# A change to a kernel

A Trainium2 kernel in raw Bass. Each change is traced through the code before it is run; then its result is given, and at the end why.

## The inputs

From the reference program:

~~~python
kernel_name = 'mk_conv_attn_hybrid_d2_conv_nchw512_r2_d289b2'
~~~

The reference program's inputs, by name, type and shape:

~~~text
x: float32 [8, 256, 32, 32]
L0_conv_norm_w: float32 [256]
L0_conv_norm_b: float32 [256]
L0_conv_qkv_w: float32 [768, 256]
L0_conv_qkv_b: float32 [768]
L0_conv_proj_w: float32 [256, 256]
L0_conv_proj_b: float32 [256]
L1_attn_W_K: float32 [256, 256]
L1_attn_b_K: float32 [256]
L1_attn_W_Q: float32 [256, 256]
L1_attn_b_Q: float32 [256]
L1_attn_W_V: float32 [256, 256]
L1_attn_b_V: float32 [256]
L1_attn_W_O: float32 [256, 256]
L1_attn_b_O: float32 [256]
L1_ffn_expert_sel: float32 [32, 256]
L1_ffn_keys: float32 [32, 256, 64]
L1_ffn_values: float32 [32, 64, 256]
~~~

## The kernel

This version passes the check below. Parts that the changes do not touch are left out, as marked.

~~~python
from contextlib import ExitStack
import numpy as np
import concourse.bass as bass
from concourse import mybir
ACT = mybir.ActivationFunctionType
ALU = mybir.AluOpType
AX_X = mybir.AxisListType.X
F32 = mybir.dt.float32
F32R = mybir.dt.float32r
BF16 = mybir.dt.bfloat16
P = 128
HALF = 512
HEADS_PER_GROUP = 4
MASKED = -1.0e30
def spread(main, side):
    out, done = [], 0
    for n, step in enumerate(main):
        out.append(step)
        upto = len(side) * (n + 1) // len(main)
        out += side[done:upto]
        done = upto
    return out
def rows_later(steps, by=2):
    out, held = [], []
    for s in steps:
        if s[0] == "row":
            held.append([s, by])
            continue
        out.append(s)
        for h in held:
            h[1] -= 1
        out += [h[0] for h in held if h[1] == 0]
        held = [h for h in held if h[1] > 0]
    return out + [h[0] for h in held]
class Steps:
    def __init__(self, tiles, halves, channel_tiles, expert_tiles):
        self.tiles, self.halves, self.groups, self.experts = tiles, halves, channel_tiles, expert_tiles
    def qk(self, st, g, halves=None):
        out = []
        for hf in range(self.halves) if halves is None else halves:
            out += [("qk", st, g, "q", hf), ("qk", st, g, "k", hf), ("stack", st, g, hf)]
        return out
    def v(self, st):
        return [("v", st, n) for n in range(self.tiles // 2)]
    def top(self, st, g, hf):
        per_half = self.tiles // self.halves
        key_halves = range(hf + 1) if st else range(self.halves)
        out = []
        for pr in range(HEADS_PER_GROUP // 2):
            for i in range(per_half * hf, per_half * (hf + 1)):
                out += [("top", st, g, pr, i, kh) for kh in key_halves]
            out += [("peak", st, g, pr, hf)] if len(key_halves) > 1 else []
            out += [("row", st, g, pr, hf)]
        return out
    def mix(self, st, g, hf, wide):
        last = self.tiles // self.halves * (hf + 1) if st else self.tiles
        return [("mix", st, g, hf, k, wide) for k in range(last)]
    def out(self, st, hf):
        return [("out", st, hf, ct) for ct in range(self.groups)]
    def first(self):
        return [("stats",), ("gn",), ("split", 0), ("split", 1)] + self.qk(0, 0) + self.v(0)[:2]
    def experts_of(self, tops):
        ups = [("up", hf, j) for hf in range(self.halves) for j in range(self.experts)]
        steps = spread(ups, tops) if tops else ups
        at = steps.index(("up", 0, self.experts - 1)) + 1
        behind = at + 2 if tops else at
        return steps[:at] + [("lower", 0)] + steps[at:behind] + [("down", 0)] + steps[behind:] + [("lower", 1)]
    def batch(self, experts):
        tops = rows_later(self.top(0, 0, 0) + self.top(0, 0, 1) + self.top(0, 1, 0) + self.top(0, 1, 1))
        if experts:
            steps = self.qk(0, 1, [0]) + [("logits",)] + self.v(0)[2:] + self.qk(0, 1, [1]) + [("inputs",)]
            steps += tops[:3] + [("turn",)] + tops[3:10] + self.experts_of(tops[10:])
        else:
            steps = self.v(0)[2:] + self.qk(0, 1) + tops
        a, b, c, d = (self.mix(0, g, hf, True) for hf in (0, 1) for g in (0, 1))
        steps += a[:1] + ([("down", 1)] if experts else []) + a[1:] + b[:1] + [("norm", 0, 0, 0), b[1], ("div", 0, 0, 0), b[2], ("fin", 0, 0, 0)] + b[3:]
        steps += c[:1] + [("norm", 0, 1, 0), c[1], ("div", 0, 1, 0), c[2], ("fin", 0, 1, 0), c[3]] + self.out(0, 0)
        steps += [c[4], ("lna", 0, 0), c[5], ("lnb", 0, 0), c[6], c[7], ("parts", 0)]
        steps += d[:1] + [("norm", 0, 0, 1), d[1]] + self.qk(1, 0, [0]) + [("div", 0, 0, 1), d[2], ("fin", 0, 0, 1)]
        t = rows_later(self.top(1, 0, 0))
        steps += d[3:5] + spread(d[5:8] + self.v(1)[:2], t)
        e, f, g, h = (self.mix(1, g, hf, hf == g) for hf in (0, 1) for g in (0, 1))
        t = rows_later(self.top(1, 1, 0))
        steps += e[:1] + [("norm", 0, 1, 1)] + self.qk(1, 1, [0]) + [("div", 0, 1, 1), e[1], e[2], ("fin", 0, 1, 1)]
        steps += [e[3]] + t[:3] + self.out(0, 1) + t[3:8] + [("lna", 0, 1)] + t[8:]
        steps += f[:1] + [("norm", 1, 0, 0), ("lnb", 0, 1), f[1], f[2], ("parts", 1), ("div", 1, 0, 0)]
        steps += self.qk(1, 0, [1]) + [("fin", 1, 0, 0)] + self.v(1)[2:]
        steps += spread([f[3]] + self.qk(1, 1, [1]), rows_later(self.top(1, 0, 1)))
        m = [g[1], ("div", 1, 1, 0), g[2], ("fin", 1, 1, 0)] + g[3:]
        t = rows_later(self.top(1, 1, 1))
        steps += g[:1] + [("norm", 1, 1, 0)] + spread(m[:-1], t[:-1]) + [m[-1], t[-1]]
        steps += h[:1] + [("norm", 1, 0, 1), h[1], ("div", 1, 0, 1), h[2], ("fin", 1, 0, 1), ("stats",), h[3]]
        steps += self.out(1, 0) + [("gn",), h[4], ("lna", 1, 0), h[5], ("split", 0), ("lnb", 1, 0), h[6], h[7]]
        steps += [("norm", 1, 1, 1), ("div", 1, 1, 1)] + self.qk(0, 0, [0]) + [("fin", 1, 1, 1)] + self.v(0)[:2]
        steps += self.out(1, 1)
        steps += [("split", 1), ("lna", 1, 1)] + self.qk(0, 0, [1]) + [("lnb", 1, 1)]
        return steps
    def last(self):
        return [("logits",), ("inputs",), ("turn",)] + self.experts_of([]) + [("down", 1)]
def added_up(s):
    return s[1] == 0 and s[3] == 0 and s[4] in (1, 2, 4, 5, 6)
LINKS = {"stats": 3, "gn": 8, "div": 2, "lna": 1, "lnb": 5, "logits": 5}
N_CONSTS = 15
def events(steps):
    kinds = {}
    def add(kind, key):
        kinds.setdefault(kind, {})[key] = len(kinds.get(kind, {})) + 1
    turn = {"one": 0, "two": 0}
    def use(bank, key):
        add(f"{bank}{turn[bank] % 2}", key)
        turn[bank] += 1
    for s in steps:
        kind = s[0]
        add(kind, s)
        if kind in ("gn", "qk", "v", "out", "lna", "lnb", "logits", "turn", "up"):
            use("one", s)
        if kind == "mix" and added_up(s):
            add("add", s)
        if kind == "mix":
            for n in range(2 if s[5] else HEADS_PER_GROUP):
                use("two" if s[5] else "one", s + (n,))
        if kind in ("top", "row"):
            use("two", s)
        if kind in ("norm", "down"):
            add("acc", s)
        if kind in ("split", "parts", "inputs"):
            add("acts", s)
        if kind == "stack":
            add(f"stacks{s[2]}{s[3]}", s[:3])
        for n in range(LINKS.get(kind, 0)):
            add("link", s + (n,))
    return kinds
def kernel_body(nc: bass.Bass, x, mats, vecs, norm_wb, sel_t, experts, out, w_dram):
    B, C, T = x.shape
    E = sel_t.shape[2]
    H = experts.shape[0] * P // E
    CT = C // P
    NH = T // HALF
    TT = T // P
    PH = HALF // P
    G = HEADS_PER_GROUP
    HD = P // G
    MID = 3 * HD
    ET = E * H // P
    EPT = P // H
    RING = 4
    SCALE = float(HD) ** -0.5
    NORM_GROUP = C // 32
    STACK = 16 * 3
    assert NH == 2 and ET * NH % RING == 0 and 4 * C == T
    plan = Steps(TT, NH, CT, ET)
    SECTIONS = {"first": plan.first(), "head": plan.batch(False), "body": plan.batch(True), "last": plan.last()}
    EVENTS = {name: events(steps) for name, steps in SECTIONS.items()}
    BEFORE = {"first": [], "head": ["first"], "body": ["first", "head"], "last": ["first", "head"]}
    class Section:
        def __init__(self, name, it=None):
            self.name, self.it = name, it
            self.steps, self.no = SECTIONS[name], EVENTS[name]
        def total(self, name, kind):
            return len(EVENTS[name].get(kind, {}))
        def value(self, kind, n, each=1):
            n += sum(self.total(b, kind) for b in BEFORE[self.name])
            if self.name == "body":
                return ((self.it - 1) * self.total("body", kind) + n) * each
            if self.name == "last":
                return ((B - 1) * self.total("body", kind) + n) * each
            return n * each
        def any(self, kind, n):
            value = n + sum(self.total(b, kind) for b in BEFORE[self.name])
            return value + ((B - 1) * self.total("body", kind) if self.name == "last" else 0) > 0
        def bank(self, u):
            return next((b, self.no[b][u]) for b in ("one0", "one1", "two0", "two1") if u in self.no.get(b, {}))
    def cols(st, i, kh):
        return min(HALF, P * (i + 1) - HALF * kh) if st else HALF
    def stacked_pairs(j):
        hi_hi, hi_lo, lo_hi = slice(0, 4, 2), slice(0, 4, 3), slice(1, 3, 1)
        return (hi_lo, hi_hi, lo_hi) if j % 2 else (hi_hi, hi_lo, lo_hi)
    def first(st, hf, k):
        return max(0, P * (k - PH * hf)) if st else 0
    def last_tile(st, hf):
        return (PH * (hf + 1) if st else TT) - 1
    def last_mix(sec, s):
        _, st, g, hf = s
        return next(m for m in sec.no["mix"] if m[1:5] == (st, g, hf, last_tile(st, hf)))
    def half(hf):
        return slice(HALF * hf, HALF * hf + HALF)
    with ExitStack() as ctx:
        def sb(name, shape, dt=F32):
            return ctx.enter_context(nc.sbuf_tensor(name, shape, dt))
        def sem(name):
            return ctx.enter_context(nc.semaphore(name))
# ... lines 192 to 195 left out
        sel_w = sb("sel_w", [P, CT, E])
        ident = sb("ident", [P, P])
        ident_bf = sb("ident_bf", [P, P], BF16)
        minus_bf = sb("minus_bf", [P, P], BF16)
        mask_qk = sb("mask_qk", [P, P], BF16)
        mask_kq = sb("mask_kq", [P, P], BF16)
        mean_w = sb("mean_w", [P, P])
        block_w = sb("block_w", [P, P])
        ones32 = sb("ones32", [P, HD])
        x_in = sb("x_in", [P, CT, T])
        x_res = sb("x_res", [P, CT, T])
        xt = sb("xt", [P, CT, HALF])
        xn = sb("xn", [P, CT, T])
        act_hi = sb("act_hi", [P, CT, T], F32R)
        act_lo = sb("act_lo", [P, CT, T], F32R)
        nat = sb("nat", [P, 4, T], F32R)
        stacks = sb("stacks", [P, 2, CT, G, T], F32R)
        q_st, k_st = stacks[:, 0, :, :, :], stacks[:, 1, :, :, :]
        v_sb = sb("v_sb", [P, TT, C])
        probs = sb("probs", [P, 2, G, HALF])
        squares = sb("squares", [P, CT, HALF])
        tops = sb("tops", [P, NH, G, TT], BF16)
        rsum = sb("rsum", [P, HALF])
        o_sb = sb("o_sb", [P, HALF])
        var_sb = sb("var_sb", [P, HALF])
        rstd = sb("rstd", [P, HALF])
        st6 = sb("st6", [P, CT, NH, 6])
        mv = sb("mv", [P, CT, 2])
        small = sb("small", [P, 8, CT, 2])
        expert_sb = sb("expert_sb", [P, RING, CT * P + C])
        pad_sel = sb("pad_sel", [P, TT, E + 8])
        top8 = sb("top8", [P, TT, 8])
        w_turn = sb("w_turn", [P, NH, P])
        rtmp = squares[:, 0, :]
# ... lines 230 to 238 left out
        ps_two = ctx.enter_context(nc.psum_tensor("ps_two", [P, 2, T], F32))
        ps_one = ctx.enter_context(nc.psum_tensor("ps_one", [P, 2, HALF], F32))
        ps_acc = ctx.enter_context(nc.psum_tensor("ps_acc", [P, 2, HALF], F32))
        passed = sem("passed")
        consts = sem("consts")
# ... lines 244 to 250 left out
        squared_read = sem("squared_read")
# ... lines 252 to 259 left out
        ln_root = sem("ln_root")
        xn_ready = sem("xn_ready")
# ... lines 262 to 267 left out
        row_ready = sem("row_ready")
        mixed = sem("mixed")
        added = sem("added")
        acc_read = sem("acc_read")
        out_read = sem("out_read")
        att_ready = sem("att_ready")
        att_hi = sem("att_hi")
        att_lo = sem("att_lo")
        squared = sem("squared")
        gates = sem("gates")
        gates_out = sem("gates_out")
        gate_in = [sem(f"gate_in{n}") for n in range(RING)]
        expert_in = [sem(f"expert_in{n}") for n in range(RING)]
        keys_up = sem("keys_up")
        keys_down = sem("keys_down")
        vals_up = sem("vals_up")
        vals_down = sem("vals_down")
        gated_up = sem("gated_up")
        gated_down = sem("gated_down")
        downed = sem("downed")
        stored = [sem(f"stored{hf}") for hf in range(NH)]
        def f(ap):
            return ap.bitcast(F32)
        def run(eng, emit):
            emit(Section("first"), None)
            emit(Section("head"), 0)
            with eng.Fori(1, B) as it:
                emit(Section("body", it), it)
            emit(Section("last"), B)
        block = ctx.enter_context(nc.Block())
        @block.sync
        def _(sp):
# ... lines 300 to 305 left out
            def emit(sec, it):
                def load_expert(m):
                    sp.dma_start(expert_sb[:, m % RING, :], experts[m % ET]).then_inc(expert_in[m % RING], 16)
                def load_gates(m):
                    hf, j = divmod(m, ET)
                    for n in range(EPT):
                        row = w_dram[EPT * j + n:EPT * j + n + 1, half(hf)]
                        sp.dma_start(gate_bc[H * n:H * n + H, m % RING, :],
                                     bass.AP(row.tensor, row.offset, [[0, H], [1, HALF]])
                                     ).then_inc(gate_in[m % RING], 16)
                def hold(semaphore, kind, n, each=1):
                    sp.wait_ge(semaphore, sec.value(kind, n, each))
                    sp.sem_inc(passed, 1)
                def read(u):
                    b, n = sec.bank(u)
                    hold(bank_read[b], b, n)
                for s in sec.steps:
# ... lines 323 to 334 left out
                    if s[0] == "stack":
# ... lines 336 to 344 left out
                        for j in range(G):
                            rows = slice(HD * j, HD * j + HD)
                            for quad, pair in enumerate(stacked_pairs(j)):
                                sp.dma_start(f(stacks[HD * quad:HD * quad + HD, :, g, j, half(hf)]),
                                             f(nat[rows, pair, half(hf)])).then_inc(stacked[g][hf][j], 16)
                    if s == ("out", 0, NH - 1, CT - 1):
                        read(s)
# ... lines 352 to 354 left out
                    if s[0] == "turn":
                        read(s)
                        for i in range(TT):
                            sp.dma_start(w_dram[:, P * i:P * i + P],
                                         w_turn[E * (i % PH):E * (i % PH) + E, i // PH, :]).then_inc(gates_out, 16)
                        hold(gates_out, "turn", sec.no["turn"][s], 16 * TT)
                        for m in range(RING):
                            load_gates(m)
                    if s[0] == "down":
# ... lines 364 to 366 left out
                        sp.dma_start(where.rearrange("a (k p) t -> p (a k) t", p=P)[:, :, half(hf)],
                                     x_res[:, :, half(hf)]).then_inc(stored[hf], 16)
            run(sp, emit)
            last = Section("last")
            sp.wait_ge(gates_out, last.value("turn", 1, 16 * TT))
            for hf in range(NH):
                sp.wait_ge(stored[hf], last.value("turn", 1, 16))
        @block.gpsimd
        def _(pool):
            pool.memset(ident[:], 0.0).then_inc(consts, 1)
            pool.memset(ident_bf[:], 0.0).then_inc(consts, 1)
            pool.memset(minus_bf[:], 0.0).then_inc(consts, 1)
            pool.memset(mask_qk[:], 0.0).then_inc(consts, 1)
            pool.memset(mask_kq[:], 0.0).then_inc(consts, 1)
            pool.memset(block_w[:], 1.0 / NORM_GROUP).then_inc(consts, 1)
            pool.memset(mean_w[:], 1.0 / C).then_inc(consts, 1)
            pool.memset(ones32[:], 1.0).then_inc(consts, 1)
            pool.wait_ge(consts, 8)
            for m, value in ((ident, 1.0), (ident_bf, 1.0), (minus_bf, -1.0)):
                pool.affine_select(out=m[:], in_=m[:], compare_op=ALU.not_equal, fill=value, base=0,
                                   pattern=[[-1, P]], channel_multiplier=1).then_inc(consts, 1)
            pool.affine_select(out=mask_qk[:], in_=mask_qk[:], compare_op=ALU.is_ge, fill=MASKED, base=0,
                               pattern=[[-1, P]], channel_multiplier=1).then_inc(consts, 1)
            pool.affine_select(out=mask_kq[:], in_=mask_kq[:], compare_op=ALU.is_ge, fill=MASKED, base=0,
                               pattern=[[1, P]], channel_multiplier=-1).then_inc(consts, 1)
            blocks = block_w[:].rearrange("p (n e) -> p n e", e=NORM_GROUP)
            pool.affine_select(out=blocks, in_=blocks, compare_op=ALU.is_ge, fill=0.0, base=0,
                               pattern=[[-NORM_GROUP, P // NORM_GROUP], [0, NORM_GROUP]],
                               channel_multiplier=1).then_inc(consts, 1)
            pool.wait_ge(consts, 14)
            pool.affine_select(out=blocks, in_=blocks, compare_op=ALU.is_ge, fill=0.0, base=NORM_GROUP - 1,
                               pattern=[[NORM_GROUP, P // NORM_GROUP], [0, NORM_GROUP]],
                               channel_multiplier=-1).then_inc(consts, 1)
            def emit(sec, it):
                def lower(m, upper_parts, parts, c, lowered):
                    pool.wait_ge(upper_parts, sec.value("up", m + 1))
                    pool.tensor_tensor(parts[:, 2 + m % 2, :], expert_sb[:, m % RING, c:c + C],
                                       f(parts[:, m % 2, :]), ALU.subtract).then_inc(lowered, 1)
                for s in sec.steps:
                    if s[0] == "inputs":
                        pool.wait_ge(acts_hi, sec.value("acts", sec.no["acts"][s]))
                        pool.tensor_tensor(act_lo[:, :, :], xn[:, :, :], f(act_hi[:, :, :]),
                                           ALU.subtract).then_inc(acts_lo, 1)
# ... lines 410 to 419 left out
        def _(pe):
            def split(acc, lhs, rhs, start, stop):
                (lh, ll), (rh, rl) = lhs, rhs
                pe.matmul(acc, lh, rh, start=start, stop=False)
                pe.matmul(acc, lh, rl, start=False, stop=False)
                return pe.matmul(acc, ll, rh, start=False, stop=stop)
            def parts(m, k, lo, hi):
                return w_hi[:, m, k, lo:hi], w_lo[:, m, k, lo:hi]
            def expert(both, m, n):
                return both[:, m % 2, P * n:P * n + P], both[:, 2 + m % 2, P * n:P * n + P]
            def acts(k, lo, hi):
                return act_hi[:, k, lo:hi], act_lo[:, k, lo:hi]
            def emit(sec, it):
                def bank(u):
                    b, n = sec.bank(u)
                    if sec.any(b, n - 1):
                        pe.wait_ge(bank_read[b], sec.value(b, n - 1))
                    return (ps_one if b[:3] == "one" else ps_two)[:, int(b[3]), :]
                def filled(mm, u):
                    mm.then_inc(bank_full[sec.bank(u)[0]], 1)
                def read(u):
                    b, n = sec.bank(u)
                    pe.wait_ge(bank_read[b], sec.value(b, n))
                def times_values(s):
# ... lines 444 to 448 left out
                    if k == 0:
                        if g == 0:
                            pe.wait_ge(v_ready, sec.value("v", sec.no["v"][("v", st, (last_tile(st, hf) - 1) // 2)]))
                        if sec.any("acc", sec.no["acc"][("norm", st, g, hf)] - 1):
                            pe.wait_ge(acc_read, sec.value("acc", sec.no["acc"][("norm", st, g, hf)] - 1))
                        if sec.any("norm", sec.no["norm"][("norm", st, g, hf)] - 1):
                            pe.wait_ge(out_read, sec.value("norm", sec.no["norm"][("norm", st, g, hf)] - 1))
                    for j in range(G):
                        c = P * g + HD * j
# ... lines 458 to 462 left out
                def sums(s):
# ... lines 464 to 467 left out
                        mm = pe.matmul(ps_acc[HD * j:HD * j + HD, 1, a:HALF], ones32[:],
                                       probs[:, sec.no["mix"][s] % 2, j, a:HALF],
                                       start=(k == 0), stop=last and (st == 1 or hf == 1))
                    if last and st == 0 and hf == 0:
                        pe.wait_ge(added, sec.value("add", sec.no["add"][("mix", st, g, hf, k - 1, wide)]))
                        for j in range(G):
                            mm = pe.matmul(ps_acc[HD * j:HD * j + HD, 1, :], ones32[:], psums[:, j, :],
                                           start=False, stop=True)
                    mm.then_inc(mixed, 1)
                def times_down(hf, j):
                    m = hf * ET + j
                    pe.wait_ge(gated_down, sec.value("up", m + 1))
                    pe.wait_ge(vals_down, sec.value("up", m + 1))
                    if j == 0:
                        pe.wait_ge(acc_read, sec.value("acc", sec.no["acc"][("down", hf)] - 1))
                    for ct in range(CT):
                        mm = split(ps_acc[:, ct, :], expert(vals_parts, m, ct), (gated_hi[:, m % 2, :], gated_lo[:, m % 2, :]),
                                   j == 0, j == ET - 1)
                    mm.then_inc(downed, 1)
                for s in sec.steps:
                    kind = s[0]
                    if kind == "gn":
                        pe.wait_ge(gn_stats, sec.value("gn", sec.no["gn"][s]))
                        filled(pe.matmul(bank(s)[:, 0:2 * CT], block_w[:],
                                         small[:, 0, :, :].rearrange("p k s -> p (k s)"),
# ... lines 493 to 578 left out
                        acc = bank(s)
                        for k in range(CT):
                            mm = split(acc, parts(4 * st + 3, k, P * ct, P * ct + P),
                                       acts(k, HALF * hf, HALF * hf + HALF), k == 0, k == CT - 1)
                        filled(mm, s)
                    elif kind == "lna":
                        _, ln, hf = s
                        for ct in range(CT):
                            read(("out", ln, hf, ct))
                        acc = bank(s)
                        for k in range(CT):
                            mm = pe.matmul(acc, mean_w[:], x_res[:, k, half(hf)], start=(k == 0), stop=(k == CT - 1))
                        filled(mm, s)
                    elif kind == "lnb":
                        pe.wait_ge(squared, sec.value("lnb", sec.no["lnb"][s]))
                        acc = bank(s)
                        for k in range(CT):
                            mm = pe.matmul(acc, mean_w[:], squares[:, k, :], start=(k == 0), stop=(k == CT - 1))
                        filled(mm, s)
                    elif kind == "logits":
                        pe.wait_ge(xn_ready, sec.value("lnb", 0))
                        acc = bank(s)
                        for i in range(TT):
                            for k in range(CT):
                                mm = pe.matmul(acc[:, E * i:E * i + E], xn[:, k, P * i:P * i + P], sel_w[:, k, :],
                                               start=(k == 0), stop=(k == CT - 1))
                        filled(mm, s)
                    elif kind == "turn":
                        pe.wait_ge(gates, sec.value("logits", 1))
                        acc = bank(s)
                        for hf in range(NH):
# ... lines 610 to 613 left out
                    elif kind == "up":
                        _, hf, j = s
                        m = hf * ET + j
                        if m == 0:
                            pe.wait_ge(acts_lo, sec.value("acts", sec.no["acts"][("inputs",)]))
                        pe.wait_ge(keys_down, sec.value("up", m + 1))
                        acc = bank(s)
                        for k in range(CT):
# ... lines 622 to 625 left out
                    elif kind == "down":
                        times_down(s[1], ET - 2)
                        times_down(s[1], ET - 1)
            pe.wait_ge(consts, N_CONSTS)
            pe.wait_ge(fills, 2)
            pe.wait_ge(weights_hi, 1)
# ... lines 632 to 634 left out
        def _(act):
# ... lines 636 to 640 left out
            def emit(sec, it):
                def full(u):
                    b, n = sec.bank(u)
                    act.wait_ge(bank_full[b], sec.value(b, n))
                    return (ps_one if b[:3] == "one" else ps_two)[:, int(b[3]), :]
                def read(u):
                    b, n = sec.bank(u)
                    act.wait_ge(bank_read[b], sec.value(b, n))
                def done(ins, u):
                    ins.then_inc(bank_read[sec.bank(u)[0]], 1)
                def logarithms():
                    return sec.value("gn", gn_seen) + sec.value("lnb", lnb_seen) + sec.value("div", div_seen)
                def inverse_root(out_, var, ready):
                    act.activation(out_, var, ACT.Ln).then_inc(logged, 1)
                    act.wait_ge(logged, logarithms())
                    act.activation(out_, out_, ACT.Exp, scale=-0.5).then_inc(ready, 1)
                def upper_keys(m):
                    r = m % RING
                    act.wait_ge(expert_in[r], (sec.value("turn", 0) * (NH * ET // RING) + m // RING + 1) * 16)
                    act.copy(keys_parts[:, m % 2, :], expert_sb[:, r, 0:C]).then_inc(keys_up, 1)
                gn_seen = lnb_seen = div_seen = 0
                for s in sec.steps:
# ... lines 663 to 698 left out
                    elif kind == "mix":
# ... lines 700 to 705 left out
                        if older in sec.no["add"]:
                            act.wait_ge(added, sec.value("add", sec.no["add"][older]))
                        if n <= 2 and sec.name == "body":
                            act.wait_ge(acc_read, sec.value("acc", sec.no["acc"][("down", NH - 1)]))
# ... lines 710 to 714 left out
                    elif kind == "norm":
                        _, st, g, hf = s
                        act.wait_ge(mixed, sec.value("mix", sec.no["mix"][last_mix(sec, s)]))
                        if sec.any("norm", sec.no["norm"][s] - 1):
                            act.wait_ge(att_ready, sec.value("div", sec.no["norm"][s] - 1))
                        act.copy(o_sb[:], ps_acc[:, 0, :]).then_inc(out_read, 1)
                    elif kind == "div":
                        _, st, g, hf = s
                        if sec.any("lnb", lnb_seen):
                            act.wait_ge(xn_ready, sec.value("lnb", lnb_seen))
                        div_seen += 1
                        act.wait_ge(acc_read, sec.value("acc", sec.no["acc"][("norm",) + s[1:]]))
                        act.activation(rstd[:], rsum[:], ACT.Ln).then_inc(logged, 1)
                        act.wait_ge(logged, logarithms())
                        act.activation(rstd[:], rstd[:], ACT.Exp, scale=-1.0).then_inc(inverse, 1)
                    elif kind == "fin":
                        _, st, g, hf = s
                        act.wait_ge(att_ready, sec.value("div", sec.no["norm"][("norm",) + s[1:]]))
                        act.activation(act_hi[:, g, half(hf)], rsum[:], ACT.Identity,
                                       bias=bias[:, 4 * st + 2, g:g + 1]).then_inc(att_hi, 1)
                    elif kind == "lna":
                        _, ln, hf = s
                        read(s)
                        n = lnb_seen
                        if sec.any("lnb", n):
                            act.wait_ge(squared_read, sec.value("lnb", n))
                        act.activation(squares[:, :, :], xn[:, :, half(hf)], ACT.Square).then_inc(squared, 1)
                    elif kind == "lnb":
                        _, ln, hf = s
                        lnb_seen += 1
                        read(s)
                        if sec.any("lnb", lnb_seen - 1):
                            act.wait_ge(xn_ready, sec.value("lnb", lnb_seen - 1))
                        act.wait_ge(att_ready, sec.value("div", div_seen))
                        inverse_root(rstd[:], var_sb[:], ln_root)
                    elif kind == "parts":
                        hf = s[1]
                        act.wait_ge(xn_ready, sec.value("lnb", sec.no["lnb"][("lnb", 0, hf)]))
                        act.copy(act_hi[:, :, half(hf)], xn[:, :, half(hf)]).then_inc(acts_hi, 1)
                    elif kind == "inputs":
                        read(("qk", 0, 1, "k", 1) if sec.name == "body" else ("logits",))
                        act.wait_ge(xn_ready, sec.value("lnb", 0))
                        act.copy(act_hi[:, :, :], xn[:, :, :]).then_inc(acts_hi, 1)
                    elif kind == "turn":
                        for g in range(CT):
# ... lines 760 to 765 left out
                    elif kind == "up":
# ... lines 767 to 771 left out
                        if m >= 2:
                            act.wait_ge(downed, sec.value("up", m - 1))
                        act.copy(gated_hi[:, m % 2, :], gated[:, m % RING, :]).then_inc(gated_up, 1)
                        act.copy(vals_parts[:, m % 2, :], expert_sb[:, m % RING, C:2 * C]).then_inc(vals_up, 1)
# ... lines 776 to 780 left out
        def _(dve):
# ... lines 782 to 786 left out
            dve.tensor_tensor(w_lo[:, :, :, :].rearrange("p m k c -> p (m k c)"), staged,
                              f(w_hi[:, :, :, :].rearrange("p m k c -> p (m k c)")),
                              ALU.subtract).then_inc(weights_lo, 1)
            dve.wait_ge(consts, N_CONSTS)
            dve.wait_ge(weights_lo, 1)
            dve.wait_ge(fills, 2)
            def emit(sec, it):
                def full(u):
                    b, n = sec.bank(u)
                    dve.wait_ge(bank_full[b], sec.value(b, n))
                    return (ps_one if b[:3] == "one" else ps_two)[:, int(b[3]), :]
                def read(u):
                    b, n = sec.bank(u)
                    dve.wait_ge(bank_read[b], sec.value(b, n))
                def done(ins, u):
                    ins.then_inc(bank_read[sec.bank(u)[0]], 1)
                def lower(m):
                    dve.wait_ge(gated_up, sec.value("up", m + 1))
                    dve.tensor_tensor(gated_lo[:, m % 2, :], gated[:, m % RING, :], f(gated_hi[:, m % 2, :]), ALU.subtract).then_inc(gated_down, 1)
                links = [0]
                def link(ins):
                    links[0] += 1
                    ins.then_inc(linked, 1)
                    dve.wait_ge(linked, sec.value("link", links[0]))
                def refine(y, var, tmp):
                    link(dve.tensor_tensor(tmp, var, y, ALU.mult))
                    link(dve.tensor_tensor(tmp, tmp, y, ALU.mult))
                    link(dve.tensor_scalar(tmp, tmp, -0.5, 1.5, ALU.mult, ALU.add))
                    link(dve.tensor_tensor(y, y, tmp, ALU.mult))
                for s in sec.steps:
# ... lines 817 to 887 left out
                    elif kind == "mix" and added_up(s):
# ... lines 889 to 895 left out
                        else:
                            dve.wait_ge(added, sec.value("add", n - 1))
                            dve.tensor_tensor(psums, psums, probs[:, sec.no["mix"][s] % 2, :, :], ALU.add).then_inc(added, 1)
                    elif kind == "norm":
                        _, st, g, hf = s
                        dve.wait_ge(mixed, sec.value("mix", sec.no["mix"][last_mix(sec, s)]))
                        if sec.any("fin", sec.no["norm"][s] - 1):
                            dve.wait_ge(att_lo, sec.value("fin", sec.no["norm"][s] - 1))
                        dve.tensor_copy(rsum[:], ps_acc[:, 1, :]).then_inc(acc_read, 1)
                    elif kind == "div":
                        _, st, g, hf = s
                        dve.wait_ge(inverse, sec.value("div", sec.no["div"][s]))
                        link(dve.tensor_tensor(rsum[:], rsum[:], rstd[:], ALU.mult))
                        link(dve.scalar_tensor_tensor(out=rsum[:], in0=rsum[:], scalar=-2.0, in1=rstd[:],
                                                      op0=ALU.add, op1=ALU.mult))
                        dve.wait_ge(out_read, sec.value("div", sec.no["div"][s]))
                        dve.scalar_tensor_tensor(out=rsum[:], in0=o_sb[:], scalar=-1.0, in1=rsum[:],
                                                 op0=ALU.mult, op1=ALU.mult).then_inc(att_ready, 1)
                    elif kind == "fin":
                        _, st, g, hf = s
                        n = sec.no["fin"][s]
                        dve.wait_ge(att_ready, sec.value("div", n))
                        dve.wait_ge(att_hi, sec.value("fin", n))
                        dve.scalar_tensor_tensor(out=act_lo[:, g, half(hf)], in0=rsum[:],
                                                 scalar=bias[:, 4 * st + 2, g:g + 1],
                                                 in1=f(act_hi[:, g, half(hf)]),
                                                 op0=ALU.add, op1=ALU.subtract).then_inc(att_lo, 1)
                    elif kind == "out":
                        _, st, hf, ct = s
                        acc = full(s)
                        before = x_res if st else x_in
                        if st == 0 and sec.name == "body":
                            dve.wait_ge(stored[hf], sec.value("turn", 1, 16))
                        done(dve.scalar_tensor_tensor(out=x_res[:, ct, half(hf)], in0=acc,
                                                      scalar=bias[:, 4 * st + 3, ct:ct + 1],
                                                      in1=before[:, ct, half(hf)], op0=ALU.add, op1=ALU.add), s)
                    elif kind == "lna":
                        _, ln, hf = s
                        acc = full(s)
                        for ct in range(CT):
                            read(("out", ln, hf, ct))
                        link(dve.tensor_tensor(xn[:, 0, half(hf)], x_res[:, 0, half(hf)], acc, ALU.subtract))
                        done(dve.tensor_tensor(xn[:, 1, half(hf)], x_res[:, 1, half(hf)], acc, ALU.subtract), s)
                    elif kind == "lnb":
                        _, ln, hf = s
                        acc = full(s)
                        done(dve.tensor_scalar(var_sb[:], acc, 1e-5, None, ALU.add), s)
                        read(s)
                        n = sec.no["lnb"][s]
                        dve.wait_ge(ln_root, sec.value("lnb", n))
                        refine(rstd[:], var_sb[:], rtmp)
                        dve.sem_inc(squared_read, 1)
                        link(dve.tensor_tensor(xn[:, 0, half(hf)], xn[:, 0, half(hf)], rstd[:], ALU.mult))
                        dve.tensor_tensor(xn[:, 1, half(hf)], xn[:, 1, half(hf)], rstd[:],
                                          ALU.mult).then_inc(xn_ready, 1)
                    elif kind == "parts":
                        hf = s[1]
                        dve.wait_ge(xn_ready, sec.value("lnb", sec.no["lnb"][("lnb", 0, hf)]))
                        dve.wait_ge(acts_hi, sec.value("acts", sec.no["acts"][s]))
                        dve.tensor_tensor(act_lo[:, :, half(hf)], xn[:, :, half(hf)], f(act_hi[:, :, half(hf)]),
                                          ALU.subtract).then_inc(acts_lo, 1)
                    elif kind == "logits":
                        read(s)
                        link(dve.tensor_scalar(w_tok, w_tok, 1.0, None, ALU.add))
# ... lines 960 to 973 left out
                    elif kind == "up":
# ... lines 975 to 977 left out
                        r = m % RING
                        dve.wait_ge(gate_in[r], (sec.value("turn", 0) * (NH * ET // RING) + m // RING + 1) * 16 * EPT)
                        if m >= RING:
                            dve.wait_ge(gated_down, sec.value("up", m + 1 - RING))
                        done(dve.scalar_tensor_tensor(out=gated[:, r, :], in0=acc, scalar=0.0,
                                                      in1=gate_bc[:, r, :], op0=ALU.max, op1=ALU.mult), s)
# ... lines 984 to 987 left out
                    elif kind == "down":
                        hf = s[1]
                        dve.wait_ge(downed, sec.value("up", (hf + 1) * ET))
                        dve.tensor_tensor(x_res[:, 0, half(hf)], ps_acc[:, 0, :], x_res[:, 0, half(hf)], ALU.add)
                        dve.tensor_tensor(x_res[:, 1, half(hf)], ps_acc[:, 1, :], x_res[:, 1, half(hf)],
                                          ALU.add).then_inc(acc_read, 1)
                assert links[0] == len(sec.no.get("link", {})), (sec.name, links[0])
            run(dve, emit)
def next_batch(it, batches):
    return it + 1 if isinstance(it, int) else (it + 1) % batches
def kernel(**inputs):
# ... lines 999 to 1001 left out
    B, C, Hh, Ww = a["x"].shape
    T = Hh * Ww
    CT = C // P
# ... lines 1005 to 1013 left out
    E, _, H = keys.shape
    ET = E * H // P
    def by_partition(m):
        return np.moveaxis(m.reshape(m.shape[:-1] + (CT, P)), -1, 0)
# ... lines 1018 to 1029 left out
    args = [nc.dram_tensor(n, v.shape, mybir.dt.from_np(v.dtype), kind="ExternalInput").ap()
            for n, v in arrays.items()]
    out = nc.dram_tensor("out_dram", (B, C, T), F32, kind="ExternalOutput").ap()
    w_dram = nc.dram_tensor("gates_dram", (E, T), F32, kind="Internal").ap()
# ... lines 1034 to 1037 left out
~~~

## The check

Each version is built for the chip and then run in the instruction-level simulator with its race detector on. The run must end, and the outputs must be finite and agree with the reference within bounds. A version can fail by a data race, a semaphore race, a deadlock, NaN or inf, wrong values, a read of memory that it has not written, or a refusal by the build. The simulator fills memory that was never written with NaN and refuses most reads of bytes that still belong to an earlier tile.

## Change 1, to the kernel above

~~~diff
--- before.py
+++ after.py
@@ -75,32 +75,32 @@
         a, b, c, d = (self.mix(0, g, hf, True) for hf in (0, 1) for g in (0, 1))
         steps += a[:1] + ([("down", 1)] if experts else []) + a[1:] + b[:1] + [("norm", 0, 0, 0), b[1], ("div", 0, 0, 0), b[2], ("fin", 0, 0, 0)] + b[3:]
         steps += c[:1] + [("norm", 0, 1, 0), c[1], ("div", 0, 1, 0), c[2], ("fin", 0, 1, 0), c[3]] + self.out(0, 0)
-        steps += [c[4], ("lna", 0, 0), c[5], ("lnb", 0, 0), c[6], c[7], ("parts", 0)]
+        steps += [c[4], ("lna", 0, 0), ("lnm", 0, 0), c[5], ("lnb", 0, 0), c[6], ("lnr", 0, 0), c[7], ("parts", 0)]
         steps += d[:1] + [("norm", 0, 0, 1), d[1]] + self.qk(1, 0, [0]) + [("div", 0, 0, 1), d[2], ("fin", 0, 0, 1)]
         t = rows_later(self.top(1, 0, 0))
         steps += d[3:5] + spread(d[5:8] + self.v(1)[:2], t)
         e, f, g, h = (self.mix(1, g, hf, hf == g) for hf in (0, 1) for g in (0, 1))
         t = rows_later(self.top(1, 1, 0))
         steps += e[:1] + [("norm", 0, 1, 1)] + self.qk(1, 1, [0]) + [("div", 0, 1, 1), e[1], e[2], ("fin", 0, 1, 1)]
-        steps += [e[3]] + t[:3] + self.out(0, 1) + t[3:8] + [("lna", 0, 1)] + t[8:]
-        steps += f[:1] + [("norm", 1, 0, 0), ("lnb", 0, 1), f[1], f[2], ("parts", 1), ("div", 1, 0, 0)]
+        steps += [e[3]] + t[:3] + self.out(0, 1) + t[3:8] + [("lna", 0, 1)] + t[8:9] + [("lnm", 0, 1)] + t[9:]
+        steps += f[:1] + [("norm", 1, 0, 0), ("lnb", 0, 1), f[1], ("lnr", 0, 1), f[2], ("parts", 1), ("div", 1, 0, 0)]
         steps += self.qk(1, 0, [1]) + [("fin", 1, 0, 0)] + self.v(1)[2:]
         steps += spread([f[3]] + self.qk(1, 1, [1]), rows_later(self.top(1, 0, 1)))
         m = [g[1], ("div", 1, 1, 0), g[2], ("fin", 1, 1, 0)] + g[3:]
         t = rows_later(self.top(1, 1, 1))
         steps += g[:1] + [("norm", 1, 1, 0)] + spread(m[:-1], t[:-1]) + [m[-1], t[-1]]
         steps += h[:1] + [("norm", 1, 0, 1), h[1], ("div", 1, 0, 1), h[2], ("fin", 1, 0, 1), ("stats",), h[3]]
-        steps += self.out(1, 0) + [("gn",), h[4], ("lna", 1, 0), h[5], ("split", 0), ("lnb", 1, 0), h[6], h[7]]
+        steps += self.out(1, 0) + [("gn",), h[4], ("lna", 1, 0), ("lnm", 1, 0), h[5], ("split", 0), ("lnb", 1, 0), h[6], ("lnr", 1, 0), h[7]]
         steps += [("norm", 1, 1, 1), ("div", 1, 1, 1)] + self.qk(0, 0, [0]) + [("fin", 1, 1, 1)] + self.v(0)[:2]
         steps += self.out(1, 1)
-        steps += [("split", 1), ("lna", 1, 1)] + self.qk(0, 0, [1]) + [("lnb", 1, 1)]
+        steps += [("split", 1), ("lna", 1, 1), ("lnm", 1, 1)] + self.qk(0, 0, [1]) + [("lnb", 1, 1), ("lnr", 1, 1)]
         return steps
     def last(self):
         return [("logits",), ("inputs",), ("turn",)] + self.experts_of([]) + [("down", 1)]
 def added_up(s):
     return s[1] == 0 and s[3] == 0 and s[4] in (1, 2, 4, 5, 6)
-LINKS = {"stats": 3, "gn": 8, "div": 2, "lna": 1, "lnb": 5, "logits": 5}
-N_CONSTS = 15
+LINKS = {"stats": 3, "gn": 8, "div": 2, "lnm": 1, "lnb": 3, "lnr": 1, "logits": 5}
+N_CONSTS = 18
 def events(steps):
     kinds = {}
     def add(kind, key):
@@ -112,7 +112,7 @@
     for s in steps:
         kind = s[0]
         add(kind, s)
-        if kind in ("gn", "qk", "v", "out", "lna", "lnb", "logits", "turn", "up"):
+        if kind in ("gn", "qk", "v", "out", "lna", "lnm", "lnb", "lnr", "logits", "turn", "up"):
             use("one", s)
         if kind == "mix" and added_up(s):
             add("add", s)
@@ -202,6 +202,7 @@
         mean_w = sb("mean_w", [P, P])
         block_w = sb("block_w", [P, P])
         ones32 = sb("ones32", [P, HD])
+        quarter_w = sb("quarter_w", [P, PH, P])
         x_in = sb("x_in", [P, CT, T])
         x_res = sb("x_res", [P, CT, T])
         xt = sb("xt", [P, CT, HALF])
@@ -217,7 +218,7 @@
         tops = sb("tops", [P, NH, G, TT], BF16)
         rsum = sb("rsum", [P, HALF])
         o_sb = sb("o_sb", [P, HALF])
-        var_sb = sb("var_sb", [P, HALF])
+        var_sb = sb("var_sb", [P, P])
         rstd = sb("rstd", [P, HALF])
         st6 = sb("st6", [P, CT, NH, 6])
         mv = sb("mv", [P, CT, 2])
@@ -274,6 +275,7 @@
         att_hi = sem("att_hi")
         att_lo = sem("att_lo")
         squared = sem("squared")
+        scaled = sem("scaled")
         gates = sem("gates")
         gates_out = sem("gates_out")
         gate_in = [sem(f"gate_in{n}") for n in range(RING)]
@@ -381,7 +383,8 @@
             pool.memset(block_w[:], 1.0 / NORM_GROUP).then_inc(consts, 1)
             pool.memset(mean_w[:], 1.0 / C).then_inc(consts, 1)
             pool.memset(ones32[:], 1.0).then_inc(consts, 1)
-            pool.wait_ge(consts, 8)
+            pool.memset(quarter_w[:], 1.0 / HD).then_inc(consts, 1)
+            pool.wait_ge(consts, 9)
             for m, value in ((ident, 1.0), (ident_bf, 1.0), (minus_bf, -1.0)):
                 pool.affine_select(out=m[:], in_=m[:], compare_op=ALU.not_equal, fill=value, base=0,
                                    pattern=[[-1, P]], channel_multiplier=1).then_inc(consts, 1)
@@ -393,7 +396,11 @@
             pool.affine_select(out=blocks, in_=blocks, compare_op=ALU.is_ge, fill=0.0, base=0,
                                pattern=[[-NORM_GROUP, P // NORM_GROUP], [0, NORM_GROUP]],
                                channel_multiplier=1).then_inc(consts, 1)
-            pool.wait_ge(consts, 14)
+            pool.affine_select(out=quarter_w[:], in_=quarter_w[:], compare_op=ALU.is_ge, fill=0.0, base=0,
+                               pattern=[[-HD, PH], [0, P]], channel_multiplier=1).then_inc(consts, 1)
+            pool.wait_ge(consts, 16)
+            pool.affine_select(out=quarter_w[:], in_=quarter_w[:], compare_op=ALU.is_ge, fill=0.0, base=HD - 1,
+                               pattern=[[HD, PH], [0, P]], channel_multiplier=-1).then_inc(consts, 1)
             pool.affine_select(out=blocks, in_=blocks, compare_op=ALU.is_ge, fill=0.0, base=NORM_GROUP - 1,
                                pattern=[[NORM_GROUP, P // NORM_GROUP], [0, NORM_GROUP]],
                                channel_multiplier=-1).then_inc(consts, 1)
@@ -474,6 +481,16 @@
                             mm = pe.matmul(ps_acc[HD * j:HD * j + HD, 1, :], ones32[:], psums[:, j, :],
                                            start=False, stop=True)
                     mm.then_inc(mixed, 1)
+                def by_quarter(acc, columns):
+                    for k in range(CT):
+                        for q in range(PH):
+                            mm = pe.matmul(acc[HD * q:HD * q + HD, 0:P], mean_w[:, 0:HD], columns(k, P * q),
+                                           start=(k == 0), stop=(k == CT - 1))
+                    return mm
+                def spread_out(acc, quarters):
+                    for q in range(PH):
+                        mm = pe.matmul(acc[:, P * q:P * q + P], quarter_w[:, q, :], quarters[:, 0:P], start=True, stop=True)
+                    return mm
                 def times_down(hf, j):
                     m = hf * ET + j
                     pe.wait_ge(gated_down, sec.value("up", m + 1))
@@ -585,16 +602,16 @@
                         _, ln, hf = s
                         for ct in range(CT):
                             read(("out", ln, hf, ct))
-                        acc = bank(s)
-                        for k in range(CT):
-                            mm = pe.matmul(acc, mean_w[:], x_res[:, k, half(hf)], start=(k == 0), stop=(k == CT - 1))
-                        filled(mm, s)
+                        filled(by_quarter(bank(s), lambda k, a: x_res[:, k, HALF * hf + a:HALF * hf + a + P]), s)
+                    elif kind == "lnm":
+                        read(("lna",) + s[1:])
+                        filled(spread_out(bank(s), var_sb), s)
                     elif kind == "lnb":
                         pe.wait_ge(squared, sec.value("lnb", sec.no["lnb"][s]))
-                        acc = bank(s)
-                        for k in range(CT):
-                            mm = pe.matmul(acc, mean_w[:], squares[:, k, :], start=(k == 0), stop=(k == CT - 1))
-                        filled(mm, s)
+                        filled(by_quarter(bank(s), lambda k, a: squares[:, k, a:a + P]), s)
+                    elif kind == "lnr":
+                        pe.wait_ge(scaled, sec.value("lnr", sec.no["lnr"][s]))
+                        filled(spread_out(bank(s), rstd), s)
                     elif kind == "logits":
                         pe.wait_ge(xn_ready, sec.value("lnb", 0))
                         acc = bank(s)
@@ -732,7 +749,7 @@
                         act.wait_ge(att_ready, sec.value("div", sec.no["norm"][("norm",) + s[1:]]))
                         act.activation(act_hi[:, g, half(hf)], rsum[:], ACT.Identity,
                                        bias=bias[:, 4 * st + 2, g:g + 1]).then_inc(att_hi, 1)
-                    elif kind == "lna":
+                    elif kind == "lnm":
                         _, ln, hf = s
                         read(s)
                         n = lnb_seen
@@ -746,7 +763,7 @@
                         if sec.any("lnb", lnb_seen - 1):
                             act.wait_ge(xn_ready, sec.value("lnb", lnb_seen - 1))
                         act.wait_ge(att_ready, sec.value("div", div_seen))
-                        inverse_root(rstd[:], var_sb[:], ln_root)
+                        inverse_root(rstd[:, 0:P], var_sb[:], ln_root)
                     elif kind == "parts":
                         hf = s[1]
                         act.wait_ge(xn_ready, sec.value("lnb", sec.no["lnb"][("lnb", 0, hf)]))
@@ -930,6 +947,8 @@
                                                       scalar=bias[:, 4 * st + 3, ct:ct + 1],
                                                       in1=before[:, ct, half(hf)], op0=ALU.add, op1=ALU.add), s)
                     elif kind == "lna":
+                        done(dve.tensor_copy(var_sb[:], full(s)[:, 0:P]), s)
+                    elif kind == "lnm":
                         _, ln, hf = s
                         acc = full(s)
                         for ct in range(CT):
@@ -937,17 +956,23 @@
                         link(dve.tensor_tensor(xn[:, 0, half(hf)], x_res[:, 0, half(hf)], acc, ALU.subtract))
                         done(dve.tensor_tensor(xn[:, 1, half(hf)], x_res[:, 1, half(hf)], acc, ALU.subtract), s)
                     elif kind == "lnb":
+                        done(dve.tensor_scalar(var_sb[:], full(s)[:, 0:P], 1e-5, None, ALU.add), s)
+                        read(s)
+                        dve.wait_ge(ln_root, sec.value("lnb", sec.no["lnb"][s]))
+                        y, var, tmp = rstd[:, 0:P], var_sb[:], rtmp[:, 0:P]
+                        link(dve.tensor_tensor(tmp, var, y, ALU.mult))
+                        link(dve.tensor_tensor(tmp, tmp, y, ALU.mult))
+                        link(dve.tensor_scalar(tmp, tmp, -0.5, 1.5, ALU.mult, ALU.add))
+                        dve.tensor_tensor(y, y, tmp, ALU.mult).then_inc(scaled, 1)
+                        dve.wait_ge(scaled, sec.value("lnb", sec.no["lnb"][s]))
+                        dve.sem_inc(squared_read, 1)
+                    elif kind == "lnr":
                         _, ln, hf = s
                         acc = full(s)
-                        done(dve.tensor_scalar(var_sb[:], acc, 1e-5, None, ALU.add), s)
+                        link(dve.tensor_tensor(xn[:, 0, half(hf)], xn[:, 0, half(hf)], acc, ALU.mult))
+                        done(dve.tensor_tensor(xn[:, 1, half(hf)], xn[:, 1, half(hf)], acc, ALU.mult), s)
                         read(s)
-                        n = sec.no["lnb"][s]
-                        dve.wait_ge(ln_root, sec.value("lnb", n))
-                        refine(rstd[:], var_sb[:], rtmp)
-                        dve.sem_inc(squared_read, 1)
-                        link(dve.tensor_tensor(xn[:, 0, half(hf)], xn[:, 0, half(hf)], rstd[:], ALU.mult))
-                        dve.tensor_tensor(xn[:, 1, half(hf)], xn[:, 1, half(hf)], rstd[:],
-                                          ALU.mult).then_inc(xn_ready, 1)
+                        dve.sem_inc(xn_ready, 1)
                     elif kind == "parts":
                         hf = s[1]
                         dve.wait_ge(xn_ready, sec.value("lnb", sec.no["lnb"][("lnb", 0, hf)]))
~~~

### Trace

1. Hunks in order.
- `batch`: adds `lnm` after each `lna` and `lnr` after each `lnb`.
- `LINKS`, `N_CONSTS`: `lna` 1 becomes `lnm` 1; `lnb` 5 becomes 3 plus `lnr` 1; 15 becomes 18.
- `events`: `lnm`, `lnr` take a `one` bank.
- SBUF: new `quarter_w` [128,4,128]; `var_sb` narrows to [128,128].
- New semaphore `scaled`.
- Pool: one memset and two selects on `quarter_w`; waits 9 and 16.
- PE: `by_quarter` and `spread_out` for the four kinds.
- ACT: Square moves to `lnm`; the root runs on `rstd[:, 0:P]`.
- DVE: `lna` copies to `var_sb`, `lnm` subtracts, `lnb` refines 128 columns, `lnr` multiplies and raises `xn_ready`.

2. Constants. Memsets give 9, matching `pool.wait_ge(consts, 9)`. Then 3 + 2 + 1 + 1 = 7 selects give 16, matching the second wait. Two more give 18 = `N_CONSTS`. The second select on `quarter_w` thus reads completed bytes. PE and DVE wait for 18 in printed lines; ACT's opening lines are left out.

3. Values of `quarter_w`. The first select keeps `p - 32q >= 0`, the second keeps `31 + 32q - p >= 0`. For q=0, partitions 0..31 hold 1/32; for q=3, 96..127. The 3-D pattern [4],[128] matches the tile's free dims.

4. Shapes. `4 * C == T`, and two channel tiles appear in the code, so C=256, T=1024, PH=4, HD=32. `by_quarter` has lhsT [128,32], moving [128,128], output partitions 32q..32q+31, columns 0..127. Starts 0/32/64/96 are legal column tiles. All operands are fp32 in SBUF, output in PSUM.

5. Are four open groups in one bank a problem? Order is k=0 q=0..3 with start, then k=1 q=0..3 without. The Trainium skill's PSUM page makes `first_mm` clear the bank only in the quadrants written, and groups in different quadrants are independent. Start on q=1 leaves q=0's bits, so k=1 adds correctly. Row 32q+r holds the mean of token 128q+t, alike for 32 rows.

6. `spread_out`: columns 128q..128q+127 get the sum over partitions 32q..32q+31 of value/32, which is the value again. Four starts hit the same quadrants at disjoint columns. Later starts clear bits but not data, and no group adds afterward. All 512 columns are written. The result equals the old broadcast mean, apart from rounding.

7. Bank counters. For the first head LN, `lna` takes bank b, `lnm` the other; `bank(s)` waits for the prior use n-1 of its own bank. `read(("lna",) + s[1:])` looks up that exact key and count, so DVE's `tensor_copy` has completed before PE reads `var_sb`. The bank's next fill needs that same count first, so no foreign increment can satisfy it. Each LN goes from two to four uses. DVE consumes the four in step order, exactly one `done` each. A shifted bank for other kinds follows `sec.bank`.

8. Who can still read `var_sb` when it is overwritten? DVE `lnb` writes it after `full(lnb)`; that PE matmul follows `lnm` in PE order, and the skill's TensorE page states matmuls complete in program order. Moreover DVE had waited for `full(lnm)`. The next `lna` copy comes after `ln_root`, which follows ACT's Ln through `logged`, and after the linked first multiply that read `var`. No reader remains.

9. `rstd`. ACT writes 0:128 after `xn_ready` at `lnb_seen - 1` and `att_ready` at `div_seen`. DVE waits for `ln_root`, refines with three links, and the last multiply increments `scaled`. PE's `lnr` waits for `scaled`. The next writer is an ACT `div` or `lnb`, which waits on `xn_ready`; DVE raises that only after `full(lnr)`, hence after PE's read. Could a `div` fall between `lnb` and `lnr`, asking for too much? The four places have `c[6]`, `f[1]`, `h[6]`, or nothing between. No cycle arises there.

10. `scaled` values: head has four `lnb` and four `lnr`, alternating, so PE and DVE ask 1,2,3,4. In body it=1 both start from 4; first and last have none. The two kinds give equal totals.

11. `squares` and `rtmp`. ACT Square at `lnm` waits for `squared_read` at the earlier count. DVE increments it after waiting `scaled`, so its temporary accesses are over, and PE's `lnb` reads ended before `full(lnb)`. PE reads the squares only after `squared`.

12. `xn`. `lnm` writes half 0 with a link, half 1 with `done`; ACT's `read(lnm)` covers both. `lnr` overwrites after `full(lnb)`, which depends on PE seeing `squared`, hence Square is done. In `lnr`, the first multiply is linked, the second incremented through `done`, then `read(s)` precedes `dve.sem_inc(xn_ready, 1)`. A bare sequencer increment alone would not prove completion, but these waits do. `parts`, `inputs` and `logits` therefore see finished data.

13. Could the new chain hang? PE `lnm` needs DVE `lna`, filled one step before. PE `lnr` needs DVE `lnb`, which needs ACT `lnb`, placed earlier in every engine's order; ACT's preceding work is no later than that step. At the tail, `lnb 1,1` then `lnr 1,1` has the same order. `times_values` is partly left out, but its printed waits ask for earlier work.

14. Links: DVE `lnm` 1, `lnb` 3, `lnr` 1, total 5 against the table's 5; `gn` keeps `refine` and its 8. The closing assertion holds on these.

15. Space: `quarter_w` adds 2048 B, `var_sb` drops 1536 B, net +512 B per partition. The total cannot be formed, since lines 192 to 195 hide allocations. A hidden view of `var_sb` or hidden SP/ACT use of an `lna` key is likewise unprintable here and remains residual risk.

16. Weighing: no fault follows from printed lines. The riskiest new access is PE's read of `rstd[:, 0:P]` in `lnr`, against ACT's later write by `div`. It is closed by `read(s)` and `dve.sem_inc(xn_ready, 1)` after `full(s)`, with ACT's `xn_ready` wait. The forecast is a pass.

Verdict before the run: it passes the check (chance of passing: 88 in 100).

### Result

The version passed the check. It also gave the right result on a Trainium2 chip.

## Why change 1 passed

A near version failed with a data race:

~~~text
PsumBankConflict: PSUM bank conflict (core 0): PE WRITE(ps_one) and the earlier PE WRITE(ps_one) both use PSUM bank 5, partitions 0-31, and nothing orders them: the earlier instruction is PE instruction #522 and engine PE is only synchronized with PE instructions through #521. PSUM collision: two Tensor Engine matmuls from different row tiles (stationary operands at SBUF partitions 0 and 32, tiling mode 32x128) write the same PSUM bank quadrant (partitions 0-127 and 0-127) without ordering. The PE array runs different row tiles of one tiling mode concurrently; on trn2 this is NRT error 1004 (PSUM_COLLISION) at 4 or more fp32 columns per matmul and silently wrong sums at 1-2 columns.
[cut]
~~~

From that version to this one (the hunks that bear on the fault; 5 others are left out):

~~~diff
--- before.py
+++ after.py
@@ -203,4 +203,5 @@
         block_w = sb("block_w", [P, P])
         ones32 = sb("ones32", [P, HD])
+        quarter_w = sb("quarter_w", [P, PH, P])
         x_in = sb("x_in", [P, CT, T])
         x_res = sb("x_res", [P, CT, T])
@@ -383,5 +384,6 @@
             pool.memset(mean_w[:], 1.0 / C).then_inc(consts, 1)
             pool.memset(ones32[:], 1.0).then_inc(consts, 1)
-            pool.wait_ge(consts, 8)
+            pool.memset(quarter_w[:], 1.0 / HD).then_inc(consts, 1)
+            pool.wait_ge(consts, 9)
             for m, value in ((ident, 1.0), (ident_bf, 1.0), (minus_bf, -1.0)):
                 pool.affine_select(out=m[:], in_=m[:], compare_op=ALU.not_equal, fill=value, base=0,
@@ -395,5 +397,9 @@
                                pattern=[[-NORM_GROUP, P // NORM_GROUP], [0, NORM_GROUP]],
                                channel_multiplier=1).then_inc(consts, 1)
-            pool.wait_ge(consts, 14)
+            pool.affine_select(out=quarter_w[:], in_=quarter_w[:], compare_op=ALU.is_ge, fill=0.0, base=0,
+                               pattern=[[-HD, PH], [0, P]], channel_multiplier=1).then_inc(consts, 1)
+            pool.wait_ge(consts, 16)
+            pool.affine_select(out=quarter_w[:], in_=quarter_w[:], compare_op=ALU.is_ge, fill=0.0, base=HD - 1,
+                               pattern=[[HD, PH], [0, P]], channel_multiplier=-1).then_inc(consts, 1)
             pool.affine_select(out=blocks, in_=blocks, compare_op=ALU.is_ge, fill=0.0, base=NORM_GROUP - 1,
                                pattern=[[NORM_GROUP, P // NORM_GROUP], [0, NORM_GROUP]],
@@ -484,7 +490,5 @@
                 def spread_out(acc, quarters):
                     for q in range(PH):
-                        mm = pe.matmul(acc[:, P * q:P * q + P], mean_w[HD * q:HD * q + HD, :],
-                                       quarters[HD * q:HD * q + HD, 0:P], start=True, stop=True,
-                                       tile_position=(HD * q, 0))
+                        mm = pe.matmul(acc[:, P * q:P * q + P], quarter_w[:, q, :], quarters[:, 0:P], start=True, stop=True)
                     return mm
                 def times_down(hf, j):
~~~

The fragile place is `spread_out`, where four matmuls write four column ranges of one `ps_one` bank, each on all 128 output partitions, with no semaphore between them. What keeps it right is `pe.matmul(acc[:, P * q:P * q + P], quarter_w[:, q, :], quarters[:, 0:P], start=True, stop=True)`. Both operands start at partition 0 and span 128 rows, so all four matmuls use the full array height and no two row tiles exist. The two `affine_select` calls leave 1/32 only in rows 32q to 32q+31, so zeros in the weights pick the quarter.

The near version picked it by position: `mean_w[HD * q:HD * q + HD, :]` with `tile_position=(HD * q, 0)`. The message names that pair: PE writes to bank 5, stationary operands at partitions 0 and 32, tiling mode 32x128, the later one unsynchronized with PE instruction #522. Disjoint columns do not help. The rule comes from the message and from the Trainium skill's PSUM page: different row tiles may not access one bank at the same time.

`by_quarter` also shares a bank, but its stationary operand `mean_w[:, 0:HD]` has 128 rows and its outputs start at partitions 0, 32, 64 and 96. These are column tiles on disjoint partitions, which that page allows.

The trace in hindsight. The forecast was right, but the main risk was not named. Steps 5 and 6 cover flag clearing in a shared bank and never ask whether two matmuls into it come from different row tiles. The facts that close it are only partly there: step 3 has the zeroed rows of `quarter_w`, step 4 the 128-row operand of `by_quarter`.

Step 12 is false in "`lnm` writes half 0 with a link, half 1 with `done`": both instructions write `half(hf)`, for channel tiles 0 and 1. Its conclusion stands. Step 13 is false for (0, 1) in "filled one step before": `t[8:9]` puts a step between `("lna", 0, 1)` and `("lnm", 0, 1)`. The `lna` step is still earlier in every engine's order, so the conclusion stands.

The constants (9, 16, 18), the links (1 + 3 + 1 = 5) and the net 512 bytes recount correctly. Steps 2, 13 and 15 touched left-out lines. The result settles the doubt about space and about hidden users of `var_sb` or an `lna` key.

To carry over. When several matmuls write one PSUM bank with no wait between them, check the start partition and height of each stationary operand: different row tiles of one tiling mode collide even at disjoint columns, while full-height operands, or column tiles on disjoint partitions, do not.
